# A change to a kernel

A Trainium2 kernel in raw Bass. Each change is traced through the code before it is run; then its result is given, and at the end why.

## The inputs

From the reference program:

~~~python
kernel_name = 'mk_adj_preln_d2_adj_r2_103d2d'
_drawn_inputs = setup_inputs
def setup_inputs(seed: int=0):
    np.random.seed(seed)
    _w = jnp.asarray
    def _rec_inputs():
        import jax
        import jax.numpy as jnp
        _gk = jax.random.key(seed)
        x = -0.000929 + 1 * jax.random.normal(jax.random.fold_in(_gk, 1), (4096, 128), jnp.float32)
        _w = (1.0 + jnp.arange(4096, dtype=jnp.float32)) ** (-0.5)
        _w = _w / _w.mean()
        _pij = jnp.clip(0.000976562 * _w[:, None] * _w[None, :], 0.0, 1.0)
        _a = jax.random.uniform(jax.random.fold_in(_gk, 2), (4096, 4096)) < _pij
        _a = jnp.logical_or(_a, jnp.eye(4096, dtype=bool))
        _af = _a.astype(jnp.float32)
        adj = _af
        return (x, adj)
    x, adj = _rec_inputs()
    def _L0_gnn_setup():
        import jax, jax.numpy as jnp
        import numpy as np
        N = 4096
        D = 128
        EDGE_P = 0.005
        key = jax.random.key(seed)
        kx, ka, kb = jax.random.split(key, 3)
        x = jax.random.normal(kx, (N, D), dtype=jnp.float32)
        adj = (jax.random.uniform(ka, (N, N)) < EDGE_P).astype(jnp.float32)
        adj = jnp.maximum(adj, jnp.eye(N, dtype=jnp.float32))
        beta = jax.random.uniform(kb, (1,), dtype=jnp.float32)
        return {'x': x, 'adj': adj, 'beta': beta}
    _L0_gnn_all = _L0_gnn_setup()
    _L0_gnn_in = {k: v for k, v in _L0_gnn_all.items() if k in ('beta',)}
    del _L0_gnn_all
    def _L1_gnn_setup():
        import jax, jax.numpy as jnp
        import numpy as np
        key = jax.random.key(seed)
        k1, k2, k3, k4 = jax.random.split(key, 4)
        n, in_dim, out_dim = (8192, 128, 128)
        h = jax.random.normal(k1, (n, in_dim), dtype=jnp.float32)
        adj = jax.random.uniform(k2, (n, n), dtype=jnp.float32)
        W_self = jax.random.normal(k3, (in_dim, out_dim), dtype=jnp.float32) * (1.0 / np.sqrt(in_dim))
        W_neigh = jax.random.normal(k4, (in_dim, out_dim), dtype=jnp.float32) * (1.0 / np.sqrt(in_dim))
        return {'h': h, 'adj': adj, 'W_self': W_self, 'W_neigh': W_neigh}
    _L1_gnn_all = _L1_gnn_setup()
    _L1_gnn_in = {k: v for k, v in _L1_gnn_all.items() if k in ('W_self', 'W_neigh')}
    del _L1_gnn_all
    return {'x': x, 'adj': adj, 'L0_gnn_beta': _L0_gnn_in['beta'], 'L1_gnn_W_self': _L1_gnn_in['W_self'], 'L1_gnn_W_neigh': _L1_gnn_in['W_neigh']}
def setup_inputs(seed=0):
    import zlib
    import numpy as np
    out = dict(_drawn_inputs(seed))
    spreads = {}
    factors = {}
    for name, (base, spread) in spreads.items():
        noise = np.random.default_rng([zlib.crc32(name.encode()), seed]).standard_normal(out[name].shape)
        drawn = base * np.exp(spread * noise) if base else spread * noise
        out[name] = jnp.asarray(drawn.astype(out[name].dtype))
    for name, factor in factors.items():
        out[name] = (out[name] * factor).astype(out[name].dtype)
    return out
~~~

## The kernel

This version passes the check below. Parts that the changes do not touch are left out, as marked.

~~~python
import concourse.bass as bass
from concourse import mybir
from contextlib import ExitStack
def gnn_program(nc, x_in, adj_in, beta_in, w_self_in, w_neigh_in, out):
    fp32, fp16, bf16, fp8 = mybir.dt.float32, mybir.dt.float16, mybir.dt.bfloat16, mybir.dt.float8e4
    u8 = mybir.dt.uint8
    ALU, ACT = mybir.AluOpType, mybir.ActivationFunctionType
    N, D = x_in.shape
    P = 128
    T = N // P
    ROWS = 512
    TPS = ROWS // P
    NS = N // ROWS
    PAIRS = T // 2
    PIECES = PAIRS // 2
    PW = 4 * P
    UNROLL = 4
    WS = 1024.0
    HS = 256.0
    CREDIT_ADJ = 3
    E_BITS = 14
    LN2 = 0.6931471805599453
    MASK = 2.0 ** 30
    EPS = 1e-5
    FP8_ONE, FP8_MINUS_ONE = 0x38, 0xB8
    TW = 2 * D + 1
    XP = 4
    TX = T // XP
# ... lines 29 to 32 left out
    with ctx:
        def sb(name, shape, dt):
            return ctx.enter_context(nc.sbuf_tensor(name, shape, dt))
        def sem(name):
            return ctx.enter_context(nc.semaphore(name))
# ... lines 38 to 50 left out
        ps = ctx.enter_context(nc.psum_tensor("ps", [P, 8, 512], fp32))
# ... lines 52 to 54 left out
        def early(count, dt):
            size = count * (2 if dt == fp16 else 4)
            ap = adj_t[:, room[0]:room[0] + size].bitcast(dt)
            room[0] += size
            return ap
# ... lines 60 to 72 left out
        def late(count, dt):
            size = count * (2 if dt == fp16 else 4) // 4
            ap = stage[:, room2[0]:room2[0] + size]
            room2[0] += size
            return ap if dt == fp32 else ap.bitcast(dt)
        w_in = late(2 * D, fp32)
        w_hi, w_lo = late(2 * D, fp16), late(2 * D, fp16)
# ... lines 80 to 94 left out
        rden = small[:, 20:24]
        stats2 = small[:, 24:30]
        mv2 = small[:, 30:32]
        mean2 = scales2[:, 0:T]
        var2 = scales2[:, T:2 * T]
        def agg_bank(g):
            return 4 * ((g + 1) % 2)
        def post_bank(g):
            return agg_bank(g) if g < NS - 1 else agg_bank(g + 1)
        def transpose_bank(g):
            return 4 + g if g < 4 else g - 4
        def tab(t, lo=0, hi=TW):
            return table[:, t * TW + lo:t * TW + hi]
        tab_v = table[:, :].rearrange("p (t w) -> p t w", w=TW)
        acc_v = acc_sb[:, :].rearrange("p (t w) -> p t w", w=TW)
        s_x = [sem(f"x_loaded{i}") for i in range(XP)]
        s_beta = sem("beta_loaded")
        s_w = sem("weights_loaded")
        s_stage = [sem(f"stage_loaded{i}") for i in range(2)]
# ... lines 114 to 130 left out
        s_ulo = sem("unit_lo_ready")
        s_hh = sem("table_high_by_gpsimd")
        s_hh_act = sem("table_high_by_scalar")
        s_tab = sem("table_ready")
        s_adjm1 = sem("adjm1_ready")
# ... lines 136 to 144 left out
        s_den = sem("denominator_step")
        s_rows = sem("rows_step")
        s_pool_waited = sem("pool_waited")
        s_dve_waited = sem("dve_waited")
# ... lines 149 to 154 left out
        s_ident2 = sem("ident2_ready")
        s_agg = sem("agg_ready")
        s_aggden = sem("agg_step")
        s_neigh = sem("neigh_ready")
        s_wsplit = sem("weights_split")
        s_post_t = sem("post_transposed")
        s_post_c = sem("post_copied")
        s_post_m = sem("post_multiplied")
        s_res = sem("result_ready")
        RS = 8
        CREDIT = 2
        ONE = 1
        block = ctx.enter_context(nc.Block())
        @block.sync
        def _(sp):
            sp.dma_start(beta, beta_in.partition_broadcast(P)).then_inc(s_beta, 16)
            for i in range(XP):
                sp.dma_start(x_sb[:, i * TX * D:(i + 1) * TX * D].rearrange("p (t d) -> p t d", d=D),
                             x_v[:, TX * i:TX * (i + 1), :]).then_inc(s_x[i], 16)
            with sp.Fori(0, NS) as s:
                with sp.Fori(0, PIECES // 2) as q:
                    for i in range(2):
                        sp.wait_ge(s_adjm1, s * PAIRS + q * 4 + (2 * i - 4 + 2 + CREDIT_ADJ))
                        sp.dma_start(stage[:, i * TPS * PW:(i + 1) * TPS * PW].rearrange("p (t c) -> p t c", c=PW),
                                     adj_v[:, bass.ds(s * TPS, TPS), bass.ds(q * 2 * PW + i * PW, PW)]
                                     ).then_inc(s_stage[i], 16)
            sp.wait_ge(s_adjm1, NS * PAIRS + CREDIT_ADJ)
            sp.dma_start(w_in[:, 0:D], w_neigh_in).then_inc(s_w, 16)
            sp.dma_start(w_in[:, D:2 * D], w_self_in).then_inc(s_w, 16)
            for g in range(NS - 1):
                sp.wait_ge(s_res, g + 1)
                sp.dma_start(out_v[:, g * TPS:(g + 1) * TPS, :],
                             x_sb[:, g * ROWS:(g + 1) * ROWS].rearrange("p (t d) -> p t d", d=D)).then_inc(s_out, 16)
            for a, b in ((T - TPS, T - 1), (T - 1, T)):
                sp.wait_ge(s_res, NS - 1 + b - (T - TPS))
                sp.dma_start(out_v[:, a:b, :], x_sb[:, a * D:b * D].rearrange("p (t d) -> p t d", d=D)).then_inc(s_out, 16)
            sp.wait_ge(s_out, 16 * (NS + 1))
        @block.gpsimd
        def _(pool):
            pool.memset(c_scale, HS).then_inc(s_first, 1)
            pool.memset(c_minus, -1.0).then_inc(s_first, 1)
            pool.memset(neg_half, -0.5).then_inc(s_first, 1)
            pool.memset(ident, 0.0).then_inc(s_ident, 1)
            pool.memset(ones_w, 1.0).then_inc(s_first, 1)
            pool.memset(tab_v[:, :, 2 * D:TW], 1.0).then_inc(s_first, 1)
            pool.wait_ge(s_ident, 1)
            pool.affine_select(out=ident, in_=ident, compare_op=ALU.not_equal, fill=1.0, base=0,
                               pattern=[[-1, P]], channel_multiplier=1).then_inc(s_ident, 1)
            pool.wait_ge(s_first, 3)
            hv = h_f.rearrange("p (t d) -> p t d", d=D)
            def high_parts(g):
                pool.wait_ge(s_h, (g + 1) * TPS)
                pool.tensor_copy(tab_v[:, g * TPS:(g + 1) * TPS, D:2 * D], hv[:, g * TPS:(g + 1) * TPS, :]).then_inc(s_hh, 1)
            def low_parts(g):
                a, b = g * TPS, (g + 1) * TPS
                if g < 2:
                    pool.wait_ge(s_hh, g + 1)
                else:
                    pool.wait_ge(s_hh_act, g - 1)
                pool.tensor_tensor(tab_v[:, a:b, 0:D], hv[:, a:b, :], tab_v[:, a:b, D:2 * D], ALU.subtract
                                   ).then_inc(s_tab, 1)
            def inverse_std(i):
                part = slice(i * TX, (i + 1) * TX)
                pool.wait_ge(s_var, i + 1)
                pool.tensor_tensor(rstd[:, part], var_e[:, part], neg_half, ALU.pow).then_inc(s_rstd, 1)
            def inverse_norm(i):
                part = slice(i * TX, (i + 1) * TX)
                pool.wait_ge(s_norm2, i + 1)
                pool.tensor_tensor(rnorm[:, part], norm2_g[:, part], neg_half, ALU.pow).then_inc(s_rnorm, 1)
# ... lines 224 to 230 left out
            for t in range(TPS):
                pool.tensor_scalar(u_f[:, t * D:(t + 1) * D], h_f[:, t * D:(t + 1) * D], rnorm[:, t:t + 1], HS,
                                   ALU.mult, ALU.mult).then_inc(s_unit_p, 1)
            for i in range(2, XP):
                inverse_norm(i)
            def convert(u):
                slot, half = u // 2, u % 2
                src = stage[:, slot * TPS * PW:(slot + 1) * TPS * PW].rearrange("p (t c) -> p t c", c=PW)
                dst = adjm1b[:, half * TPS * 2 * P:(half + 1) * TPS * 2 * P].rearrange("p (t c) -> p t c", c=2 * P)
                pool.tensor_scalar(dst, src[:, :, half * 2 * P:(half + 1) * 2 * P], -FP8_MINUS_ONE, FP8_MINUS_ONE,
                                   ALU.mult, ALU.add).then_inc(s_adjm1, 1)
            def scales_of_x2(s):
                var, mean = var2[:, s * TPS:(s + 1) * TPS], mean2[:, s * TPS:(s + 1) * TPS]
                at = s * 3
                pool.wait_ge(s_var2, (s + 1) * TPS)
                pool.tensor_tensor(var, var, neg_half[:, 0:TPS], ALU.pow).then_inc(s_pool2, 1)
                pool.wait_ge(s_pool2, at + 1)
                pool.tensor_tensor(var, var, c_scale, ALU.mult).then_inc(s_pool2, 1)
                pool.wait_ge(s_pool2, at + 2)
                pool.tensor_tensor(mean, mean, var, ALU.mult).then_inc(s_pool2, 1)
                pool.wait_ge(s_pool2, at + 3)
                pool.tensor_tensor(mean, mean, c_minus, ALU.mult).then_inc(s_rs2, 1)
            for n in range(PAIRS):
                if n % 2 == 0:
                    pool.wait_ge(s_stage[n // 2 % 2], (n // UNROLL + 1) * 16)
                if n >= 2:
                    pool.wait_ge(s_scores, n - 1 + CREDIT)
                convert(n % UNROLL)
                if n == 1:
                    high_parts(0)
                    low_parts(0)
                    high_parts(1)
                    low_parts(1)
                elif n % 2 == 0 and 4 <= n + 2 < PAIRS:
                    low_parts(n // 2 + 1)
            for s in range(1, NS):
                with pool.Fori(0, PAIRS // UNROLL) as k:
                    for u in range(UNROLL):
                        if u % 2 == 0:
                            pool.wait_ge(s_stage[u // 2], (k + (s * (PIECES // 2) + 1)) * 16)
                        pool.wait_ge(s_scores, k * UNROLL + (s * PAIRS + u - 1 + CREDIT))
                        pool.sem_inc(s_pool_waited, 1)
                        convert(u)
                if s >= 2:
# ... lines 275 to 283 left out
        def _(act):
            act.preload_act_table(ACT.Exp)
            def unit_high(g):
                act.wait_ge(s_tp, g + 1)
                act.activation(unit_t[:, g * ROWS:(g + 1) * ROWS], ps[:, transpose_bank(g), :], ACT.Copy
                               ).then_inc(s_uhi, 1)
            for i in range(XP):
                act.wait_ge(s_scales, i + 1)
                for t in range(i * TX, (i + 1) * TX):
                    act.activation(h_f[:, t * D:(t + 1) * D], x_sb[:, t * D:(t + 1) * D], ACT.Relu,
                                   bias=bias_h[:, t:t + 1], scale=scale_h[:, t:t + 1]).then_inc(s_h, 1)
            act.wait_ge(s_rnorm_s, 1)
            act.wait_ge(s_h, T)
            for t in range(TPS, 2 * TPS):
                act.activation(u_f[:, t * D:(t + 1) * D], h_f[:, t * D:(t + 1) * D], ACT.Copy,
                               scale=rnorm_s[:, t:t + 1]).then_inc(s_unit_a, 1)
            hv = h_f.rearrange("p (t d) -> p t d", d=D)
            def table_high(g):
                act.activation(tab_v[:, g * TPS:(g + 1) * TPS, D:2 * D], hv[:, g * TPS:(g + 1) * TPS, :], ACT.Copy
                               ).then_inc(s_hh_act, 1)
            for g in range(0, NS, 2):
                unit_high(g)
                unit_high(g + 1)
                if g + 2 < NS:
                    table_high(g + 2)
                    table_high(g + 3)
            def evacuate(s):
                act.wait_ge(s_pvlo, s * PAIRS + CREDIT)
                act.wait_ge(s_rows, s * (TPS * RS) + ONE)
                act.activation(acc_v[:, 2:TPS, :], ps[:, 2:TPS, 0:TW], ACT.Copy).then_inc(s_evac_a, 1)
            def exps(s, k, evacuated):
                for u in range(UNROLL):
                    n = s * PAIRS + k * UNROLL + u
                    bank = 4 + 2 * (u % 2)
                    hi = e_hi[:, (u % 2) * 2 * ROWS:(u % 2 + 1) * 2 * ROWS]
                    sc = ps[:, bank:bank + 2, :].rearrange("p a b -> p (a b)")
                    if u == 1 and evacuated:
                        evacuate(s)
                    act.wait_ge(s_scores, n + 1 + CREDIT)
                    act.wait_ge(s_pvhi, n - 1 + CREDIT)
                    act.wait_ge(s_adjt, n - 1 + CREDIT)
                    act.activation(hi, sc, ACT.Exp, bias=exp_bias, scale=exp_scale).then_inc(s_ehi, 1)
                    act.activation(sc, sc, ACT.Exp, bias=exp_bias, scale=exp_scale).then_inc(s_exp, 1)
            with act.Fori(0, PAIRS // UNROLL) as k:
                exps(0, k, False)
            with act.Fori(1, NS) as s:
                exps(s, 0, True)
                with act.Fori(1, PAIRS // UNROLL) as k:
                    exps(s, k, False)
            for t in range(T):
                if t == TPS:
                    evacuate(NS)
                if t % TPS == 0:
                    act.wait_ge(s_rs2, t // TPS + 1)
                act.activation(h2_f[:, t * D:(t + 1) * D], x_sb[:, t * D:(t + 1) * D], ACT.Relu,
                               bias=mean2[:, t:t + 1], scale=var2[:, t:t + 1]).then_inc(s_h2, 1)
            for g in range(NS):
                b0 = post_bank(g)
                if g >= 1:
                    act.wait_ge(s_post_m, g)
                for i in range(2 if g < NS - 1 else 1):
                    act.wait_ge(s_post_t, 2 * g + i + 1)
                    act.activation(parts_t[:, i * 2 * ROWS:(i + 1) * 2 * ROWS], ps[:, b0 + i, :].bitcast(fp16), ACT.Copy
                                   ).then_inc(s_post_c, 1)
            for t in range(TPS):
                own = slice(t * P, (t + 1) * P)
                act.wait_ge(s_post_t, 2 * NS + t)
                act.activation(parts_t[:, 2 * ROWS:4 * ROWS].rearrange("p (a c) -> p a c", a=2)[:, :, own],
                               ps[:, post_bank(NS - 1) + 1, :].bitcast(fp16).rearrange("p (a c) -> p a c", a=2)[:, :, own],
                               ACT.Copy).then_inc(s_post_c, 1)
        @block.vector
        def _(dve):
            steps = [0]
            def then(ins):
                steps[0] += 1
                ins.then_inc(s_step, 1)
                dve.wait_ge(s_step, steps[0])
            mv_v = mv.rearrange("p (t c) -> p t c", c=2)
            def variances(i):
                dve.wait_ge(s_x[i], 16)
                for t in range(i * TX, (i + 1) * TX):
                    last = dve.bn_stats(stats[:, t * 6:(t + 1) * 6], x_sb[:, t * D:(t + 1) * D])
                then(last)
                for t in range(i * TX, (i + 1) * TX):
                    last = dve.bn_aggr(mv[:, t * 2:(t + 1) * 2], stats[:, t * 6:(t + 1) * 6])
                then(last)
                dve.tensor_scalar(var_e[:, i * TX:(i + 1) * TX], mv_v[:, i * TX:(i + 1) * TX, 1], EPS, None,
                                  ALU.add).then_inc(s_var, 1)
            def scales(i):
                part = slice(i * TX, (i + 1) * TX)
                dve.wait_ge(s_rstd, i + 1)
                then(dve.tensor_scalar(scale_h[:, part], rstd[:, part], HS, None, ALU.mult))
                dve.scalar_tensor_tensor(bias_h[:, part], mv_v[:, part, 0], -1.0, scale_h[:, part],
                                         ALU.mult, ALU.mult).then_inc(s_scales, 1)
            def norms(i):
                part = slice(i * TX, (i + 1) * TX)
                for t in range(i * TX, (i + 1) * TX):
                    dve.wait_ge(s_h, t + 1)
                    last = dve.tensor_tensor_reduce(
                        out=u_f[:, t * D:(t + 1) * D], in0=h_f[:, t * D:(t + 1) * D], in1=h_f[:, t * D:(t + 1) * D],
                        scale=1.0, scalar=0.0, op0=ALU.mult, op1=ALU.add, accum_out=norm2[:, t:t + 1])
                then(last)
                dve.tensor_scalar(norm2_g[:, part], norm2[:, part], 1e-20, None, ALU.max).then_inc(s_norm2, 1)
            def units(i):
                dve.wait_ge(s_rnorm, i + 1)
                for t in range(i * TX, (i + 1) * TX):
                    dve.tensor_scalar(u_f[:, t * D:(t + 1) * D], h_f[:, t * D:(t + 1) * D], rnorm[:, t:t + 1], HS,
                                      ALU.mult, ALU.mult).then_inc(s_unit, 1)
            def unit_low(g):
                dve.wait_ge(s_uhi, g + 1)
                dve.tensor_tensor(unit_t[:, N + g * ROWS:N + (g + 1) * ROWS], ps[:, transpose_bank(g), :],
                                  unit_t[:, g * ROWS:(g + 1) * ROWS], ALU.subtract).then_inc(s_ulo, 1)
# ... lines 396 to 411 left out
            dve.wait_ge(s_ident, 2)
            dve.tensor_scalar(mask_id[:, :], ident, b_inv, MASK * HS * HS, ALU.mult, ALU.mult).then_inc(s_maskid, 1)
            variances(0)
            variances(1)
# ... lines 416 to 423 left out
            dve.wait_ge(s_rnorm, 1)
            dve.tensor_scalar(rnorm_s, rnorm[:, 0:TX], HS, None, ALU.mult).then_inc(s_rnorm_s, 1)
            norms(2)
            units(1)
# ... lines 428 to 436 left out
            def finish_rows(step, done, x_row, acc, at, mean_dst, var_dst):
                def after(i):
                    dve.wait_ge(s_rows, at + i + ONE)
                ne, den, r = no_edge[:, 0:1], den_s[:, 0:1], rden[:, 0:1]
                if step == 0:
                    dve.wait_ge(s_evac_v, done + ONE)
                    dve.wait_ge(s_evac_a, done + ONE)
                    dve.tensor_scalar(ne, acc(2 * D, 1), 0.0, None, ALU.is_equal).then_inc(s_rows, 1)
                    after(1)
                    dve.scalar_tensor_tensor(den, acc(2 * D, 1), HS, ne, ALU.mult, ALU.add).then_inc(s_rows, 1)
                    after(2)
                    dve.reciprocal(r, den).then_inc(s_rows, 1)
                if step == 1:
                    after(3)
                    dve.scalar_tensor_tensor(x_row, acc(0, D), r, x_row, ALU.mult, ALU.add).then_inc(s_rows, 1)
                if step == 2:
                    after(4)
                    dve.scalar_tensor_tensor(x_row, acc(D, D), r, x_row, ALU.mult, ALU.add).then_inc(s_rows, 1)
                    after(5)
                    dve.scalar_tensor_tensor(x_row, mean_h[:, :], ne, x_row, ALU.mult, ALU.add).then_inc(s_rows, 1)
                if step == 3:
                    after(6)
                    dve.sem_inc(s_dve_waited, 1)
                    dve.bn_stats(stats2, x_row).then_inc(s_rows, 1)
                    after(7)
                    dve.sem_inc(s_dve_waited, 1)
                    dve.bn_aggr(mv2, stats2).then_inc(s_rows, 1)
                    after(8)
                    dve.tensor_copy(mean_dst, mv2[:, 0:1])
                    dve.tensor_scalar(var_dst, mv2[:, 1:2], EPS, None, ALU.add).then_inc(s_var2, 1)
            def transposed_edges(at, slot, pairs_before):
                dve.wait_ge(s_ehi, pairs_before + 1)
                dve.tensor_scalar(adj_tb[:, at], e_hi[:, slot * 2 * ROWS:(slot + 1) * 2 * ROWS], 0.0, FP8_ONE,
                                  ALU.is_gt, ALU.mult).then_inc(s_adjt, 1)
            h2_v = h2_f.rearrange("p (t d) -> p t d", d=D)
            def second_table(g):
                a, b = g * TPS, (g + 1) * TPS
                dve.wait_ge(s_h2, (g + 1) * TPS)
                dve.tensor_copy(tab_v[:, a:b, D:2 * D], h2_v[:, a:b, :]).then_inc(s_hh2, 1)
                dve.wait_ge(s_hh2, g + 1)
                dve.tensor_tensor(tab_v[:, a:b, 0:D], h2_v[:, a:b, :], tab_v[:, a:b, D:2 * D], ALU.subtract
                                  ).then_inc(s_tab2, 1)
# ... lines 479 to 498 left out
            def evacuate(s):
                dve.wait_ge(s_pvlo, s * PAIRS + (PAIRS + CREDIT))
                dve.tensor_copy(acc_v[:, 0:2, :], ps[:, 0:2, 0:TW]).then_inc(s_evac_v, 1)
            transposed_edges(slice(0, 2 * ROWS), 0, 0)
            with dve.Fori(0, PAIRS // UNROLL) as k:
# ... lines 504 to 514 left out
            last_rows = [x_sb[:, (T - TPS + t) * D:(T - TPS + t + 1) * D] for t in range(TPS)]
            dve.wait_ge(s_evac_v, NS + ONE)
            dve.wait_ge(s_evac_a, NS + ONE)
            then(dve.tensor_scalar(no_edge, acc_v[:, :, 2 * D], 0.0, None, ALU.is_equal))
            then(dve.scalar_tensor_tensor(den_s, acc_v[:, :, 2 * D], HS, no_edge, ALU.mult, ALU.add))
            then(dve.reciprocal(rden, den_s))
            second_table(1)
            for t in range(TPS):
                last = dve.scalar_tensor_tensor(last_rows[t], acc_v[:, t, 0:D], rden[:, t:t + 1], last_rows[t],
                                                ALU.mult, ALU.add)
            then(last)
            second_table(2)
            for t in range(TPS):
                last = dve.scalar_tensor_tensor(last_rows[t], acc_v[:, t, D:2 * D], rden[:, t:t + 1], last_rows[t],
                                                ALU.mult, ALU.add)
            then(last)
            second_table(3)
            for t in range(TPS):
                last = dve.scalar_tensor_tensor(last_rows[t], mean_h[:, :], no_edge[:, t:t + 1], last_rows[t],
                                                ALU.mult, ALU.add)
            then(last)
            last_st = acc_sb[:, 0:TPS * 6]
# ... lines 537 to 543 left out
            then(dve.tensor_copy(mean2[:, T - TPS:T], last_mv[:, :, 0]))
            dve.tensor_scalar(var2[:, T - TPS:T], last_mv[:, :, 1], EPS, None, ALU.add).then_inc(s_var2, TPS)
            for g in range(4, NS - 1):
                second_table(g)
            dve.wait_ge(s_w, 32)
            then(dve.tensor_scalar(w_hi, w_in, WS, None, ALU.mult))
            dve.scalar_tensor_tensor(w_lo, w_in, WS, w_hi, ALU.mult, ALU.subtract).then_inc(s_wsplit, 1)
            second_table(NS - 1)
            xg = x_sb[:, :].rearrange("p (g r) -> p g r", r=ROWS)
            for g in range(NS - 1):
                b0 = agg_bank(g)
                dve.wait_ge(s_agg, g + 1)
                then(dve.tensor_scalar(den_s, ps[:, b0:b0 + 4, 2 * D], 1.0, None, ALU.max))
                then(dve.reciprocal(rden, den_s))
                for t in range(TPS):
                    last = dve.tensor_scalar(neigh[:, t * D:(t + 1) * D], ps[:, b0 + t, 0:D], rden[:, t:t + 1], None,
                                             ALU.mult)
                then(last)
                for t in range(TPS):
                    last = dve.scalar_tensor_tensor(neigh[:, t * D:(t + 1) * D], ps[:, b0 + t, D:2 * D],
                                                    rden[:, t:t + 1], neigh[:, t * D:(t + 1) * D], ALU.mult, ALU.add)
                then(last)
                then(dve.tensor_copy(neigh_p[:, 0:ROWS], neigh))
                dve.tensor_tensor(neigh_p[:, ROWS:2 * ROWS], neigh, neigh_p[:, 0:ROWS], ALU.subtract
                                  ).then_inc(s_neigh, 1)
                dve.wait_ge(s_post_m, g + 1)
                dve.scalar_tensor_tensor(xg[:, g, :], ps[:, post_bank(g) + 2, :], 1.0 / (HS * WS), xg[:, g, :],
                                         ALU.mult, ALU.add).then_inc(s_res, 1)
            g = NS - 1
            for t in range(TPS):
                own, low = slice(t * D, (t + 1) * D), slice(ROWS + t * D, ROWS + (t + 1) * D)
                bank = agg_bank(g) + t
                dve.wait_ge(s_agg, g + t + 1)
                then(dve.tensor_scalar(den_s[:, t:t + 1], ps[:, bank, 2 * D:TW], 1.0, None, ALU.max))
                then(dve.reciprocal(rden[:, t:t + 1], den_s[:, t:t + 1]))
                then(dve.tensor_scalar(neigh[:, own], ps[:, bank, 0:D], rden[:, t:t + 1], None, ALU.mult))
                then(dve.scalar_tensor_tensor(neigh[:, own], ps[:, bank, D:2 * D], rden[:, t:t + 1], neigh[:, own],
                                              ALU.mult, ALU.add))
                then(dve.tensor_copy(neigh_p[:, own], neigh[:, own]))
                dve.tensor_tensor(neigh_p[:, low], neigh[:, own], neigh_p[:, own], ALU.subtract).then_inc(s_neigh, 1)
                dve.wait_ge(s_post_m, g + t + 1)
                dve.scalar_tensor_tensor(xg[:, g, own], ps[:, post_bank(g) + 2, own], 1.0 / (HS * WS), xg[:, g, own],
                                         ALU.mult, ALU.add).then_inc(s_res, 1)
        @block.tensor
        def _(pe):
            pe.wait_ge(s_ident, 2)
            def unit_transpose(g):
                if g == 0:
                    pe.wait_ge(s_unit_p, TPS)
                elif g == 1:
                    pe.wait_ge(s_unit_a, TPS)
                else:
                    pe.wait_ge(s_unit, (g - 1) * TPS)
                for t in range(TPS):
                    at = (g * TPS + t) * D
                    last = pe.transpose(ps[:, transpose_bank(g), t * P:(t + 1) * P], u_f[:, at:at + D], ident)
                last.then_inc(s_tp, 1)
            def scores(s, pair, par, n):
                pe.wait_ge(s_elo, n - 1 + CREDIT)
                pe.wait_ge(s_adjm1, n + 1 + CREDIT_ADJ)
                for c in range(2):
                    dst = ps[:, 4 + 2 * par + c, :]
                    ch = pair * (2 * P) + c * P
                    hi_j, lo_j = unit_t[:, bass.ds(ch, P)], unit_t[:, bass.ds(N + ch, P)]
# ... lines 608 to 616 left out
            def attend(part, pair, par, n, start=False, end=False):
                high = part is e_hi
                lo = 0 if high else D
                if high:
                    pe.wait_ge(s_ehi, n + 1)
                else:
                    pe.wait_ge(s_elo, n + 1 + CREDIT)
                for c in range(2):
                    mov = table[:, bass.ds((pair * 2 + c) * TW + lo, TW - lo)]
                    for t in range(TPS):
                        at = par * 2 * ROWS + c * ROWS + t * P
                        last = pe.matmul(ps[:, t, lo:TW], part[:, at:at + P], mov,
                                         start=start and c == 0, stop=end and c == 1)
                last.then_inc(s_pvhi if high else s_pvlo, 1)
            EARLY = NS - 2
            for g in range(EARLY):
# ... lines 633 to 640 left out
            with pe.Fori(0, NS) as s:
                def body(k, first, end):
                    for u in range(UNROLL):
# ... lines 644 to 648 left out
                        else:
                            with pe.If(s < NS - 1):
                                scores(nc.s_assert_within(s + 1, 1, NS - 1, skip_runtime_bounds_check_because=
                                    "the branch is not taken in the last supertile"), 0, 0, n + 1)
                        if first and u == 0:
                            pe.wait_ge(s_ulo, NS)
                            pe.wait_ge(s_evac_v, s + ONE)
                            pe.wait_ge(s_evac_a, s + ONE)
                        if u % 2 == 0:
                            pe.wait_ge(s_tab, k * 2 + (u // 2 + 1))
                        attend(e_hi, k * UNROLL + u, u % 2, n, start=first and u == 0)
                        if not (first and u == 0):
                            attend(e_lo, k * UNROLL + (u - 1), (u - 1) % 2, n - 1)
                    if end:
                        with pe.If(s < 1):
                            for t in range(T):
                                for lo in (0, D):
                                    pe.matmul(ps[:, 0, 3 * D:4 * D], ones_w[:, :], tab(t, lo, lo + D),
                                                     start=False, stop=False, skip_group_check=True)
                        attend(e_lo, PAIRS - 1, (PAIRS - 1) % 2, n, end=True)
# ... lines 669 to 671 left out
                body(PAIRS // UNROLL - 1, False, True)
            def transpose_parts(g, which, tiles):
                dst = ps[:, post_bank(g) + which, :].bitcast(fp16)
                for part in range(2):
                    for t in tiles:
                        if which == 1:
                            src = neigh_p[:, part * ROWS + t * D:part * ROWS + (t + 1) * D]
                        else:
                            src = tab(g * TPS + t, D - part * D, 2 * D - part * D)
                        at = part * ROWS + t * P
                        last = pe.transpose(dst[:, at:at + P], src, ident2)
                last.then_inc(s_post_t, 1)
            def multiply_parts(g, which, tiles):
                w = slice(D - which * D, 2 * D - which * D)
                for t in tiles:
                    at = which * 2 * ROWS + t * P
                    high, low = parts_t[:, at:at + P], parts_t[:, at + ROWS:at + ROWS + P]
                    for i, (a, b) in enumerate(((low, w_hi), (high, w_lo), (high, w_hi))):
                        last = pe.matmul(ps[:, post_bank(g) + 2, t * P:(t + 1) * P], a, b[:, w],
                                         start=(which == 0 and t == 0 and i == 0), stop=(which == 1 and i == 2),
                                         skip_group_check=True)
                if which == 1:
                    last.then_inc(s_post_m, 1)
            ALL = range(TPS)
            pe.wait_ge(s_adjt, NS * PAIRS + CREDIT)
            def aggregate(g, t, b):
                at = (g * T + b) * ROWS + t * P
                return pe.matmul(ps[:, agg_bank(g) + t, 0:TW], adj_t[:, at:at + P], tab(b), start=(b == 0),
                                 stop=(b == T - 1))
            for g in range(NS - 1):
                if g == 1:
                    pe.wait_ge(s_evac_v, NS + ONE)
                    pe.wait_ge(s_evac_a, NS + ONE)
                if g >= 2:
                    pe.wait_ge(s_res, g - 1)
                for b in range(T):
                    if g == 0 and b % TPS == 0:
                        pe.wait_ge(s_tab2, b // TPS + 1)
                    for t in ALL:
                        last = aggregate(g, t, b)
                    if g >= 1 and b == T // 4:
                        if g == 1:
                            pe.wait_ge(s_ident2, 2)
                            pe.wait_ge(s_wsplit, 1)
                        pe.wait_ge(s_neigh, g)
                        transpose_parts(g - 1, 0, ALL)
                        transpose_parts(g - 1, 1, ALL)
                    if g >= 1 and b == T // 2:
                        pe.wait_ge(s_post_c, 2 * g)
                        multiply_parts(g - 1, 0, ALL)
                        multiply_parts(g - 1, 1, ALL)
                last.then_inc(s_agg, 1)
            g = NS - 1
            pe.wait_ge(s_res, g - 1)
            for t in ALL:
                for b in range(T):
                    last = aggregate(g, t, b)
                    if t == 0 and b == T * 3 // 4:
                        pe.wait_ge(s_neigh, g)
                        transpose_parts(g - 1, 0, ALL)
                        transpose_parts(g - 1, 1, ALL)
                    if t == 1 and b == T // 4:
                        pe.wait_ge(s_post_c, 2 * g)
                        multiply_parts(g - 1, 0, ALL)
                        multiply_parts(g - 1, 1, ALL)
                    if t == 1 and b == T - 1:
                        pe.wait_ge(s_res, g)
                        transpose_parts(g, 0, ALL)
                    if t == 2 and b == T // 2:
                        pe.wait_ge(s_neigh, g + 1)
                        transpose_parts(g, 1, [0])
                        pe.wait_ge(s_post_c, 2 * g + 1)
                        multiply_parts(g, 0, ALL)
                    if t == 2 and b == T - 1:
                        pe.wait_ge(s_post_c, 2 * g + 2)
                        multiply_parts(g, 1, [0])
                    if t == 3 and b == T // 4:
                        pe.wait_ge(s_neigh, g + 2)
                        transpose_parts(g, 1, [1])
                    if t == 3 and b == T // 2:
                        pe.wait_ge(s_post_c, 2 * g + 3)
                        multiply_parts(g, 1, [1])
                        pe.wait_ge(s_neigh, g + 3)
                        transpose_parts(g, 1, [2])
                    if t == 3 and b == T * 3 // 4:
                        pe.wait_ge(s_post_c, 2 * g + 4)
                        multiply_parts(g, 1, [2])
                last.then_inc(s_agg, 1)
            pe.wait_ge(s_neigh, g + 4)
            transpose_parts(g, 1, [3])
            pe.wait_ge(s_post_c, 2 * g + 5)
            multiply_parts(g, 1, [3])
_INS = ["x", "adj", "L0_gnn_beta", "L1_gnn_W_self", "L1_gnn_W_neigh"]
def kernel(**inputs):
    import numpy as _np
    import concourse.bacc as _bacc
    from concourse import mybir as _mybir
    from concourse.bass_utils import run_bass_kernel_spmd as _run
    nc = _bacc.Bacc("TRN2", target_bir_lowering=False, num_devices=1)
    arrays, args = {}, []
    for name in _INS:
        a = _np.ascontiguousarray(inputs[name])
        arrays[f"in_{name}_dram"] = a
        args.append(nc.dram_tensor(f"in_{name}_dram", a.shape, _mybir.dt.from_np(a.dtype), kind="ExternalInput").ap())
    shape = inputs["x"].shape
    args.append(nc.dram_tensor("out_0_dram", shape, _mybir.dt.float32, kind="ExternalOutput").ap())
    gnn_program(nc, *args)
    r = _run(nc, [arrays], core_ids=[0])
    return r.results[0]["out_0_dram"]
~~~

## The check

Each version is built for the chip and then run in the instruction-level simulator with its race detector on. The run must end, and the outputs must be finite and agree with the reference within bounds. A version can fail by a data race, a semaphore race, a deadlock, NaN or inf, wrong values, a read of memory that it has not written, or a refusal by the build. The simulator fills memory that was never written with NaN and refuses most reads of bytes that still belong to an earlier tile.

## Change 1, to the kernel above

~~~diff
--- before.py
+++ after.py
@@ -101,6 +101,8 @@
             return 4 * ((g + 1) % 2)
         def post_bank(g):
             return agg_bank(g) if g < NS - 1 else agg_bank(g + 1)
+        def out_bank(g, t):
+            return post_bank(g) + (3 if g == NS - 1 and t == TPS - 1 else 2)
         def transpose_bank(g):
             return 4 + g if g < 4 else g - 4
         def tab(t, lo=0, hi=TW):
@@ -161,6 +163,7 @@
         s_post_c = sem("post_copied")
         s_post_m = sem("post_multiplied")
         s_res = sem("result_ready")
+        HIGH_BY_ACT = (2, 3)
         RS = 8
         CREDIT = 2
         ONE = 1
@@ -186,7 +189,7 @@
                 sp.dma_start(out_v[:, g * TPS:(g + 1) * TPS, :],
                              x_sb[:, g * ROWS:(g + 1) * ROWS].rearrange("p (t d) -> p t d", d=D)).then_inc(s_out, 16)
             for a, b in ((T - TPS, T - 1), (T - 1, T)):
-                sp.wait_ge(s_res, NS - 1 + b - (T - TPS))
+                sp.wait_ge(s_res, NS + 1 + b - (T - 1))
                 sp.dma_start(out_v[:, a:b, :], x_sb[:, a * D:b * D].rearrange("p (t d) -> p t d", d=D)).then_inc(s_out, 16)
             sp.wait_ge(s_out, 16 * (NS + 1))
         @block.gpsimd
@@ -207,10 +210,10 @@
                 pool.tensor_copy(tab_v[:, g * TPS:(g + 1) * TPS, D:2 * D], hv[:, g * TPS:(g + 1) * TPS, :]).then_inc(s_hh, 1)
             def low_parts(g):
                 a, b = g * TPS, (g + 1) * TPS
-                if g < 2:
-                    pool.wait_ge(s_hh, g + 1)
+                if g in HIGH_BY_ACT:
+                    pool.wait_ge(s_hh_act, g - 1)
                 else:
-                    pool.wait_ge(s_hh_act, g - 1)
+                    pool.wait_ge(s_hh, g + 1 if g < 2 else g - 1)
                 pool.tensor_tensor(tab_v[:, a:b, 0:D], hv[:, a:b, :], tab_v[:, a:b, D:2 * D], ALU.subtract
                                    ).then_inc(s_tab, 1)
             def inverse_std(i):
@@ -262,7 +265,10 @@
                     high_parts(1)
                     low_parts(1)
                 elif n % 2 == 0 and 4 <= n + 2 < PAIRS:
-                    low_parts(n // 2 + 1)
+                    g = n // 2 + 1
+                    if g not in HIGH_BY_ACT:
+                        high_parts(g)
+                    low_parts(g)
             for s in range(1, NS):
                 with pool.Fori(0, PAIRS // UNROLL) as k:
                     for u in range(UNROLL):
@@ -304,12 +310,12 @@
             for g in range(0, NS, 2):
                 unit_high(g)
                 unit_high(g + 1)
-                if g + 2 < NS:
-                    table_high(g + 2)
-                    table_high(g + 3)
+                if g == 0:
+                    for tg in HIGH_BY_ACT:
+                        table_high(tg)
             def evacuate(s):
                 act.wait_ge(s_pvlo, s * PAIRS + CREDIT)
-                act.wait_ge(s_rows, s * (TPS * RS) + ONE)
+                act.wait_ge(s_rows, s * (TPS * RS) + (ONE - 2))
                 act.activation(acc_v[:, 2:TPS, :], ps[:, 2:TPS, 0:TW], ACT.Copy).then_inc(s_evac_a, 1)
             def exps(s, k, evacuated):
                 for u in range(UNROLL):
@@ -345,9 +351,8 @@
                     act.wait_ge(s_post_t, 2 * g + i + 1)
                     act.activation(parts_t[:, i * 2 * ROWS:(i + 1) * 2 * ROWS], ps[:, b0 + i, :].bitcast(fp16), ACT.Copy
                                    ).then_inc(s_post_c, 1)
-            for t in range(TPS):
-                own = slice(t * P, (t + 1) * P)
-                act.wait_ge(s_post_t, 2 * NS + t)
+            for i, own in enumerate((slice(0, 2 * P), slice(2 * P, 3 * P), slice(3 * P, 4 * P))):
+                act.wait_ge(s_post_t, 2 * NS + i)
                 act.activation(parts_t[:, 2 * ROWS:4 * ROWS].rearrange("p (a c) -> p a c", a=2)[:, :, own],
                                ps[:, post_bank(NS - 1) + 1, :].bitcast(fp16).rearrange("p (a c) -> p a c", a=2)[:, :, own],
                                ACT.Copy).then_inc(s_post_c, 1)
@@ -550,6 +555,11 @@
             dve.scalar_tensor_tensor(w_lo, w_in, WS, w_hi, ALU.mult, ALU.subtract).then_inc(s_wsplit, 1)
             second_table(NS - 1)
             xg = x_sb[:, :].rearrange("p (g r) -> p g r", r=ROWS)
+            def result(g, cols, products):
+                dve.wait_ge(s_post_m, products)
+                bank = out_bank(g, cols.start // D)
+                dve.scalar_tensor_tensor(xg[:, g, cols], ps[:, bank, cols], 1.0 / (HS * WS), xg[:, g, cols],
+                                         ALU.mult, ALU.add).then_inc(s_res, 1)
             for g in range(NS - 1):
                 b0 = agg_bank(g)
                 dve.wait_ge(s_agg, g + 1)
@@ -566,9 +576,8 @@
                 then(dve.tensor_copy(neigh_p[:, 0:ROWS], neigh))
                 dve.tensor_tensor(neigh_p[:, ROWS:2 * ROWS], neigh, neigh_p[:, 0:ROWS], ALU.subtract
                                   ).then_inc(s_neigh, 1)
-                dve.wait_ge(s_post_m, g + 1)
-                dve.scalar_tensor_tensor(xg[:, g, :], ps[:, post_bank(g) + 2, :], 1.0 / (HS * WS), xg[:, g, :],
-                                         ALU.mult, ALU.add).then_inc(s_res, 1)
+                if g < NS - 2:
+                    result(g, slice(0, ROWS), g + 1)
             g = NS - 1
             for t in range(TPS):
                 own, low = slice(t * D, (t + 1) * D), slice(ROWS + t * D, ROWS + (t + 1) * D)
@@ -579,11 +588,16 @@
                 then(dve.tensor_scalar(neigh[:, own], ps[:, bank, 0:D], rden[:, t:t + 1], None, ALU.mult))
                 then(dve.scalar_tensor_tensor(neigh[:, own], ps[:, bank, D:2 * D], rden[:, t:t + 1], neigh[:, own],
                                               ALU.mult, ALU.add))
+                if t == 0:
+                    dve.wait_ge(s_post_t, 2 * g)
                 then(dve.tensor_copy(neigh_p[:, own], neigh[:, own]))
                 dve.tensor_tensor(neigh_p[:, low], neigh[:, own], neigh_p[:, own], ALU.subtract).then_inc(s_neigh, 1)
-                dve.wait_ge(s_post_m, g + t + 1)
-                dve.scalar_tensor_tensor(xg[:, g, own], ps[:, post_bank(g) + 2, own], 1.0 / (HS * WS), xg[:, g, own],
-                                         ALU.mult, ALU.add).then_inc(s_res, 1)
+                if t == 1:
+                    result(g - 1, slice(0, ROWS), g)
+                if t == 2:
+                    result(g, slice(0, 2 * D), g + 1)
+            result(g, slice(2 * D, 3 * D), g + 2)
+            result(g, slice(3 * D, 4 * D), g + 3)
         @block.tensor
         def _(pe):
             pe.wait_ge(s_ident, 2)
@@ -687,8 +701,9 @@
                     at = which * 2 * ROWS + t * P
                     high, low = parts_t[:, at:at + P], parts_t[:, at + ROWS:at + ROWS + P]
                     for i, (a, b) in enumerate(((low, w_hi), (high, w_lo), (high, w_hi))):
-                        last = pe.matmul(ps[:, post_bank(g) + 2, t * P:(t + 1) * P], a, b[:, w],
-                                         start=(which == 0 and t == 0 and i == 0), stop=(which == 1 and i == 2),
+                        new_bank = t == 0 or out_bank(g, t) != out_bank(g, t - 1)
+                        last = pe.matmul(ps[:, out_bank(g, t), t * P:(t + 1) * P], a, b[:, w],
+                                         start=(which == 0 and new_bank and i == 0), stop=(which == 1 and i == 2),
                                          skip_group_check=True)
                 if which == 1:
                     last.then_inc(s_post_m, 1)
@@ -726,40 +741,36 @@
             for t in ALL:
                 for b in range(T):
                     last = aggregate(g, t, b)
-                    if t == 0 and b == T * 3 // 4:
+                    if t == 1 and b == T // 4:
                         pe.wait_ge(s_neigh, g)
                         transpose_parts(g - 1, 0, ALL)
                         transpose_parts(g - 1, 1, ALL)
-                    if t == 1 and b == T // 4:
+                    if t == 2 and b == T // 8:
                         pe.wait_ge(s_post_c, 2 * g)
                         multiply_parts(g - 1, 0, ALL)
                         multiply_parts(g - 1, 1, ALL)
-                    if t == 1 and b == T - 1:
+                        transpose_parts(g, 0, ALL)
+                    if t == 2 and b == T * 3 // 4:
+                        pe.wait_ge(s_neigh, g + 2)
+                        transpose_parts(g, 1, [0, 1])
+                    if t == 2 and b == T - 1:
                         pe.wait_ge(s_res, g)
-                        transpose_parts(g, 0, ALL)
-                    if t == 2 and b == T // 2:
-                        pe.wait_ge(s_neigh, g + 1)
-                        transpose_parts(g, 1, [0])
                         pe.wait_ge(s_post_c, 2 * g + 1)
                         multiply_parts(g, 0, ALL)
-                    if t == 2 and b == T - 1:
+                    if t == 3 and b == T // 4:
                         pe.wait_ge(s_post_c, 2 * g + 2)
-                        multiply_parts(g, 1, [0])
-                    if t == 3 and b == T // 4:
-                        pe.wait_ge(s_neigh, g + 2)
-                        transpose_parts(g, 1, [1])
-                    if t == 3 and b == T // 2:
-                        pe.wait_ge(s_post_c, 2 * g + 3)
-                        multiply_parts(g, 1, [1])
+                        multiply_parts(g, 1, [0, 1])
+                    if t == 3 and b == T * 5 // 8:
                         pe.wait_ge(s_neigh, g + 3)
                         transpose_parts(g, 1, [2])
-                    if t == 3 and b == T * 3 // 4:
-                        pe.wait_ge(s_post_c, 2 * g + 4)
+                    if t == 3 and b == T - 2:
+                        pe.wait_ge(s_post_c, 2 * g + 3)
+                        pe.wait_ge(s_res, g + 1)
                         multiply_parts(g, 1, [2])
                 last.then_inc(s_agg, 1)
             pe.wait_ge(s_neigh, g + 4)
             transpose_parts(g, 1, [3])
-            pe.wait_ge(s_post_c, 2 * g + 5)
+            pe.wait_ge(s_post_c, 2 * g + 4)
             multiply_parts(g, 1, [3])
 _INS = ["x", "adj", "L0_gnn_beta", "L1_gnn_W_self", "L1_gnn_W_neigh"]
 def kernel(**inputs):
~~~

### Trace

1. Hunks in order. Constants: T=32, TPS=4, NS=8, PAIRS=16, RS=8, CREDIT=2, ONE=1.
- `out_bank`: post_bank+2, but +3 for g=7, t=3.
- `HIGH_BY_ACT = (2, 3)`.
- The last two stores wait on `s_res` 9 and 10 (before: 10, 11).
- `low_parts` waits on `s_hh_act` for g=2,3, otherwise on `s_hh`.
- Pool runs `high_parts(g)` for g=4..7.
- ACT runs `table_high` for 2 and 3 only.
- ACT `evacuate` waits on `s_rows` at 32s−1 instead of 32s+1.
- ACT tail copies: three instead of four, bank post_bank(7)+1, `s_post_t`, `s_post_c`.
- New `result`; result(6) is deferred; new wait `s_post_t >= 14` before `neigh_p` is written at t=0.
- `multiply_parts` uses `out_bank` and `new_bank`.
- The PE tail is reordered.

2. Table high parts. Pool: n=1 gives g=0,1; n=2,4,...,12 give g=2..7. `s_hh` counts high(0)=1, high(1)=2, high(4)=3, high(5)=4, high(6)=5, high(7)=6. Waits: g=0→1, 1→2, 4→3, 7→6; each names its own copy. `s_hh_act` counts 1 and 2; g=2 waits 1, g=3 waits 2. `high_parts(g)` waits `s_h >= (g+1)*TPS`. Operands are SBUF only. `s_tab` still counts 8.

3. Is `h_f` still intact when Pool reads it later? The allocation lines are left out; `early` carves from `adj_t`, which `transposed_edges` appears to fill from offset 0. `low_parts(g)` already reads the same rows `hv[:, a:b, :]` at the same n, after the new `high_parts(g)` completes (`s_hh` wait). The new read therefore ends before an existing read of identical bytes, so whatever `s_tab` protects covers both. The removed `table_high(4..7)` carried no waits.

4. ACT `evacuate` writes `acc_v[:, 2:4, :]`. `s_rows` per tile t of a supertile, relative to `at`: increments 1 (`ne`, reads acc), 2 (`den`, reads acc), 3, 4 (reads acc(0,D)), 5 (reads acc(D,D)), 6 (`mean_h`), 7 (`bn_stats`), 8 (`bn_aggr`). With ONE pre-credited, increment i of tile 3 brings the count to base+24+i+1. The last acc read is i=5: base+30. The new threshold is base+32−1 = base+31, increment 6. The write stays behind every acc read, with one increment to spare.

5. Can threshold base+31 be met by different increments? `s_rows` comes from DVE only. Increment 7 follows `after(6)`, which waits at+6+ONE = base+31 with at=base+24, the same value; increment 6 follows `after(5)`. The increments form a chain, and 31 is a value DVE itself waits on. The `sem_inc(s_dve_waited, 1)` sits right after it. `four_pairs` and the loop calling `finish_rows` are left out, so the base is taken from the passing constant 32s+1. For s=1 the threshold is 31, which is positive. Lowering a wait cannot deadlock.

6. Banks in the tail. agg_bank(6)=4·(7%2)=4, post_bank(6)=4. agg_bank(7)=0, post_bank(7)=agg_bank(8)=4. Group 7 aggregates into banks 0–3; both groups transpose into banks 4 and 5, multiply into 6; tile 3 of group 7 uses 7.

7. Counts. `s_post_t`: groups 0–6 give 14; T(7,0)=15, T(7,1,[0,1])=16, [2]=17, [3]=18. ACT waits: g=6→13, 14; g=7→15; tail 16, 17, 18. `s_post_c`: 14, then 15, 16, 17, 18; PE waits 14, 15, 16, 17, 18 match. `s_post_m`: group 6=7, [0,1]=8, [2]=9, [3]=10; `result` waits 7, 8, 9, 10. `s_res`: groups 0–5 give 6, result(6)=7, then 8, 9, 10. Stores: b=31 → 9+0=9 covers tiles 28–30; b=32 → 10. g=6 waits 7. `s_neigh`: 7, then 8..11; PE waits 7, 9, 10, 11.

8. Deadlock? PE at t=1,b=8 waits `s_neigh` 7: DVE needs only `s_agg` 7. DVE t=0 needs `s_agg` 8 (end of PE t=0), then `s_post_t` 14, given at t=1,b=8. DVE t=1 needs `s_agg` 9, raises `s_neigh` to 9, then waits `s_post_m` 7, given at t=2,b=4. PE t=2,b=24 waits `s_neigh` 9, b=31 waits `s_res` 7: both reachable. DVE t=2 needs `s_agg` 10, raises `s_neigh` 10, waits `s_post_m` 8 from t=3,b=8. PE b=20 waits 10, b=30 waits `s_res` 8. No cycle. `pe.wait_ge(s_res, 6)` before the loop is met by result(5), which needs `s_post_m` 6 from loop g=6.

9. `neigh_p` overwrite at g=7, t=0 versus T(6,1) reading it: the removed `s_post_m` wait is replaced by `dve.wait_ge(s_post_t, 2 * g)` = 14, the increment on T(6,1). Later tiles write disjoint columns after that wait. In the loop, group 6's write follows result(5), as before.

10. Banks 4–7 versus DVE reads of aggregate 6. T(6,*) waits `s_neigh` 7, which follows those reads through the `then` chain. Bank 7 is first rewritten at t=2,b=31, later still.

11. Bank 4: T(7,0) overwrites after `s_post_c` 14, which covers ACT's read (13). The dropped `s_res` wait guarded bank 6, not 4. ACT's read at 15 has no later writer.

12. Bank 5: T(7,1,[0,1]) follows `s_post_c` 14. T[2] follows the wait for 16; T[3] follows the wait for 17. Each ACT read ends before the next PE write to the bank.

13. `parts_t`. ACT g=7 waits `s_post_m` 7 before rewriting the first half; the tail copies come later in ACT's stream behind that wait. Copy 17 writes column block 2 while M(7,1,[0,1]) reads blocks 0,1; copy 18 writes block 3. Disjoint bytes.

14. Bank 6. result(6) reads after `s_post_m` 7; M(7,0) waits `s_res` 7. result(7, 0:256) reads after 8; the next PE write to bank 6, M(7,1,[2]), waits `s_res` 8. result(7, 256:384) reads bank 6 after 9 while M(7,1,[3]) writes bank 7. The Trainium skill, "PSUM — Partial Sum Buffer", makes collisions a matter of bank and quadrant, so the split to bank 7 removes that overlap. result(7, 384:512): 384//128=3 → bank 7, after 10.

15. Written-bits. The same page states that a first matmul clears bits of the whole bank only, on the quadrants it writes, and others overwrite where clear. M(7,0): t=0 starts bank 6, t=1,2 overwrite cleared columns; t=3 has `new_bank` true and starts bank 7. which=1 accumulates. Transposes touch banks 4 and 5 only. For g<7, `new_bank` is true only at t=0.

16. Does moving T(7,0) earlier read `tab(28..31)` before it is written? `s_tab2` up to 8 was awaited in g=0. DVE same-engine neighbours: `result` shares no bytes with the preceding `neigh_p` subtraction.

17. Weighing. No certain fault was found. The riskiest new accesses are ACT's earlier write of `acc_v`, closed by `s_rows` base+31 lying past the last acc read at base+30, and the `neigh_p` rewrite, closed by the `s_post_t` 14 wait. The forecast is a pass.

Verdict before the run: it passes the check (chance of passing: 77 in 100).

### Result

The version passed the check.

## Why change 1 passed

A near version failed with a data race:

~~~text
PsumBankConflict: PSUM bank conflict (core 0): PE WRITE(ps) and the earlier DVE READ(ps) both use PSUM bank 6, partitions 0-31, and nothing orders them: the earlier instruction is DVE instruction #884 and engine PE is only synchronized with DVE instructions through #883.
[cut]
~~~

From that version to this one:

~~~diff
--- before.py
+++ after.py
@@ -102,4 +102,6 @@
         def post_bank(g):
             return agg_bank(g) if g < NS - 1 else agg_bank(g + 1)
+        def out_bank(g, t):
+            return post_bank(g) + (3 if g == NS - 1 and t == TPS - 1 else 2)
         def transpose_bank(g):
             return 4 + g if g < 4 else g - 4
@@ -556,5 +558,6 @@
             def result(g, cols, products):
                 dve.wait_ge(s_post_m, products)
-                dve.scalar_tensor_tensor(xg[:, g, cols], ps[:, post_bank(g) + 2, cols], 1.0 / (HS * WS), xg[:, g, cols],
+                bank = out_bank(g, cols.start // D)
+                dve.scalar_tensor_tensor(xg[:, g, cols], ps[:, bank, cols], 1.0 / (HS * WS), xg[:, g, cols],
                                          ALU.mult, ALU.add).then_inc(s_res, 1)
             for g in range(NS - 1):
@@ -699,6 +702,7 @@
                     high, low = parts_t[:, at:at + P], parts_t[:, at + ROWS:at + ROWS + P]
                     for i, (a, b) in enumerate(((low, w_hi), (high, w_lo), (high, w_hi))):
-                        last = pe.matmul(ps[:, post_bank(g) + 2, t * P:(t + 1) * P], a, b[:, w],
-                                         start=(which == 0 and t == 0 and i == 0), stop=(which == 1 and i == 2),
+                        new_bank = t == 0 or out_bank(g, t) != out_bank(g, t - 1)
+                        last = pe.matmul(ps[:, out_bank(g, t), t * P:(t + 1) * P], a, b[:, w],
+                                         start=(which == 0 and new_bank and i == 0), stop=(which == 1 and i == 2),
                                          skip_group_check=True)
                 if which == 1:
@@ -762,4 +766,5 @@
                     if t == 3 and b == T - 2:
                         pe.wait_ge(s_post_c, 2 * g + 3)
+                        pe.wait_ge(s_res, g + 1)
                         multiply_parts(g, 1, [2])
                 last.then_inc(s_agg, 1)
~~~

The weakest place is PSUM bank 6 in the tail, where `post_bank(7) + 2` = 4 + 2 holds group 7's products. The old tail read each tile right after its own product. The new one has DVE read in three pieces while PE still accumulates other columns.

The deciding rule is in the message and in the Trainium skill, "PSUM — Partial Sum Buffer": two engines may not use one bank and quadrant unordered, even at disjoint columns.

Two lines keep it right. `pe.wait_ge(s_res, g + 1)` = 8 holds `multiply_parts(g, 1, [2])` until `result(g, slice(0, 2 * D), g + 1)` has finished reading. `out_bank` sends tile 3 to bank 7, so `multiply_parts(g, 1, [3])` cannot meet `result(g, slice(2 * D, 3 * D), g + 2)` in bank 6. `new_bank` starts the accumulation in bank 7.

The near version had neither line. There PE's last wait on DVE before tile 2's product was `s_neigh` 10, given by the subtraction just before that `result`. This fits "synchronized with DVE instructions through #883" against the read at #884. The tile 3 pair has the same spacing behind `s_neigh` 11, but its read follows the read of columns 0:256 on DVE and waits for `s_post_m` 9, so both accesses of the tile 2 pair come first. The tile 3 conflict alone was not run. On the chip the rule rests on the skill page, not on the simulator pass.

The trace in hindsight. One detail was false: step 13 has copy 17 running while `multiply_parts(g, 1, [0, 1])` reads, but that copy waits for `s_post_t` 17, which PE gives after those matmuls; the bytes are disjoint either way. Step 14 decided it: it named the `s_res` 8 wait and the move to bank 7, the two guards the near version lacked. Step 17 ranked `acc_v` and `neigh_p` as the riskiest accesses, while the near run failed on bank 6. Step 3 rested on left-out allocation lines and guessed what fills `adj_t`. Steps 4 and 5 took the `s_rows` base from the passing constant, since the loop that calls `finish_rows` is left out. The pass settles both doubts for the simulator only.

To carry over. When a tail is reordered so that results are read from a PSUM bank in pieces while matmuls still write other columns, list every read and write of that bank in order. Each PE write must be ordered after the previous read, for example by a wait on that read's own increment, or use a different bank or quadrant.
